# A change to a kernel

A Trainium2 kernel in raw Bass. Each change is traced through the code before it is run; then its result is given, and at the end why.

## The inputs

From the reference program:

~~~python
kernel_name = 'mk_flamingo_gated_d1_seqx_r4_439fe1'
~~~

The reference program's inputs, by name, type and shape:

~~~text
x: float32 [8, 256, 512]
ctx_2048: float32 [8, 256, 512]
g_xattn: float32 [1]
g_ffn: float32 [1]
L0_xattn_Wq: float32 [1024, 512]
L0_xattn_Wk: float32 [512, 128]
L0_xattn_Wv: float32 [512, 128]
L0_xattn_Wsk: float32 [512, 128]
L0_xattn_Wsv: float32 [512, 128]
L0_xattn_Wo: float32 [512, 512]
L0_ffn_w_router: float32 [512, 128]
L0_ffn_w_gate: float32 [512, 2048]
L0_ffn_w_up: float32 [512, 2048]
L0_ffn_w_down: float32 [256, 512]
L0_ffn_amplitudes: float32 [128, 8, 2]
L0_ffn_expert_scale: float32 [128]
L0_ffn_shared_w_gate: float32 [512, 512]
L0_ffn_shared_w_up: float32 [512, 512]
L0_ffn_shared_w_down: float32 [512, 512]
~~~

## The kernel

This version passes the check below. Parts that the changes do not touch are left out, as marked.

~~~python
from contextlib import ExitStack
import numpy as np
import concourse.bass as bass
from concourse import mybir
ALU = mybir.AluOpType
ACT = mybir.ActivationFunctionType
AX = mybir.AxisListType
F32 = mybir.dt.float32
F32R = mybir.dt.float32r
P = 128
B, T, HID = 8, 256, 512
H, HK = 32, 8
G = H // HK
# ... lines 14 to 16 left out
HQ = W // 2
HC = HID // P
TB = T // P
# ... lines 20 to 32 left out
NG = 4
# ... lines 34 to 57 left out
SPILLED = B - 4
LAG = 18
# ... lines 60 to 68 stand in the diff
EARLY_STATS = (11, 13)
# ... lines 70 to 84 stand in the diff
def due(n, offset, first=0):
    b, rest = divmod(n - offset, UNITS)
    return b if rest == 0 and first <= b < B else None
def queries_due(n, r, part, after=0):
    if n == EARLY_Q[r][part] + after:
        return 1
    return due(n, Q_PROJ[r][part] + after, 2)
def stats_due(n, t):
    return 2 if n == EARLY_STATS[t] else due(n, STATS[t], 3)
# ... lines 94 to 103 left out
def x1_roots_slot(b):
    return wo_slots(b, 1)[-1] + (3 if b < B - 1 else 2)
def x_turn_slot(b, t):
    return (62, 63)[t] if b == B - 1 else (87, 91)[t] if b == SPILLED else (73, 77)[t]
def x_split_slot(b, t):
    return x_turn_slot(b, t) + 1 if b >= SPILLED and b != SPILLED + 1 else TURN_X[t] + 1
def wo_due(n, t, part):
    found = [b for b in range(B - 1) if b * UNITS + wo_slots(b, t)[part] == n]
    return found[0] if found else None
def batch_at(n, slot, first=0):
    found = [b for b in range(first, B) if b * UNITS + slot(b) == n]
    return found[0] if found else None
TILES_S = [(0, 0), (0, 1), (1, 0), (1, 1), (0, 2), (1, 2), (0, 3), (1, 3)] + [(n, t) for n in (2, 3) for t in range(4)]
ROUTED, ROUTER_PIECES = NG - 1, 6
LOAD_ROUTER, SPLIT_ROUTER, LAST_ROUTER = -12, (-6, -5), 34
ROUTER_AT = {s: divmod(i, ROUTER_PIECES) for i, s in enumerate((0, 3, 4, 5, 6, 7, 9, 11, 12, 13, 14, 15, 16, 17, 19, 20, 21, 22))}
ROUTED_AT = {max(s for s in ROUTER_AT if ROUTER_AT[s][0] == q) + 1: q for q in range(ROUTED)}
# ... lines 121 to 130 left out
def projections():
    order = [("k", 0, 0), ("v", 0, 0)] + [("q", 0, r) for r in range(G)] + [("k", 1, 0), ("q", 1, 0), ("q", 1, 1)]
    for n in range(SLOTS):
        jobs = [("k", due(n, K_PROJ[0], 2), 0)] + [("q", queries_due(n, i, 0), i) for i in range(G)]
        jobs += [("v", due(n, V_PROJ[0], 1), 0)]
        jobs += [("wo", batch_at(n, lambda b: wo_slots(b, t)[0]), t) for t in range(TB)]
        order += [job for job in jobs if job[1] is not None]
    return {job: n for n, job in enumerate(order)}
def turns():
    order = [("prep", b, t) for b in range(2) for t in range(TB)]
    for n in range(SLOTS):
        jobs = [("prep", due(n, PREP[t], 2), t) for t in range(TB)] + [("turn_v", due(n, TURN_V), 0)]
        jobs += [("x", batch_at(n, lambda b: x_turn_slot(b, t), B - 2), t) for t in range(TB)]
        jobs += [("logits", 0 if n - END in LOGITS_AT else None, LOGITS_AT.get(n - END))]
        order += [job for job in jobs if job[1] is not None]
    return {job: n for n, job in enumerate(order)}
def moves():
    order = []
    for n in range(SLOTS):
        order += [job for job in (("x", due(n, MOVE_X)), ("prep", due(n, MOVE_PREP, 2))) if job[1] is not None and job not in BY_TENSOR]
    return {job: n for n, job in enumerate(order)}
def build(nc, a, out):
    ctx = ExitStack()
    base = -(-nc.sbuf_base // 64) * 64
    KIB = 1024
# ... lines 156 to 162 left out
    def little(name, shape, dt=F32):
        n = int(np.prod(shape[1:])) * 4
# ... lines 165 to 168 left out
    AT = {h: at(f"actT_{h}", (48 + n * 8) * KIB, [P, 2 * HC, T], F32R) for n, h in enumerate(("hi", "lo"))}
# ... lines 170 to 174 left out
    XN = at("xn_rows", 144 * KIB, [P, TB, HID])
# ... lines 176 to 186 left out
    X1 = at("x1_rows", 201 * KIB, [P, TB, HID])
    X1N = at("x1_normal", 208 * KIB, [P, TB, HID])
    XQ = at("row_quarters", 212 * KIB, [P, 4, TB, P])
# ... lines 190 to 253 left out
    ctx_first, ctx_in, x_in, x1_in = sem("ctx_first"), sem("ctx_in"), sem("x_in"), sem("x1_in")
# ... lines 255 to 259 left out
    stats_done, rstd_done, xn_done = sem("stats_done"), sem("rstd_done"), sem("xn_done")
    prep_t, prep_hi = sem("prep_t"), sem("prep_hi")
    q_mm, k_mm, v_mm, q_hi, k_hi = sem("q_mm"), sem("k_mm"), sem("v_mm"), sem("q_hi"), sem("k_hi")
    pj_done, turn_done = sem("pj_done"), sem("turn_done")
# ... lines 264 to 271 left out
    oT_hi, oT_lo, wo_mm, x1_ag, x1_rt, x1_n = (
        sem("oT_hi"), sem("oT_lo"), sem("wo_mm"), sem("x1_ag"), sem("x1_rt"), sem("x1_n"))
    xT_mm, xT_hi, x1_kept, xT_kept = sem("xT_mm"), sem("xT_hi"), sem("x1_kept"), sem("xT_kept")
    xT_in = [sem(f"xT_in{q}") for q in range(SPILLED // 2)]
    quarters_in, quarters_out, x_split = sem("quarters_in"), sem("quarters_out"), sem("x_split")
# ... lines 277 to 291 left out
    c_in = [sem("c_in0"), sem("c_in1")]
# ... lines 293 to 299 stand in the diff
    kv_d = [a[f"L0_xattn_{n}"].rearrange("(c p) n -> p c n", p=P) for n in ("Wsk", "Wk", "Wsv", "Wv")]
# ... lines 301 to 327 left out
    JOBS, TURNS, MOVES = projections(), turns(), moves()
# ... lines 329 to 332 left out
    def place(*job):
        return FIRST_BANKS[job] if job in FIRST_BANKS else PJ[:, JOBS[job] % 2, :]
    def turn_place(*job):
        kind, b, t = job
        if job == LAST_TURN:
            return PJ[:, len(JOBS) % 2, :]
        if kind == "prep" and b < 2 and t == 1:
            return (PJ[:, 0, :], FIRST_BANKS["k", 0, 0])[b]
        return PT_
    def passed(*job):
# ... lines 343 to 350 stand in the diff
        return slice(None), slice(HC, 2 * HC), slice(t * P, (t + 1) * P)
# ... lines 352 to 366 left out
    def chunks(v):
        return v.rearrange("p (c n) -> p c n", c=HC)
    def xT_place(h, b, t):
        if b < SPILLED:
            return XS[h][:, :, t * P:(t + 1) * P] if h == "hi" else XS[h][:, t]
        return XT[h][:, b, :, t * P:(t + 1) * P]
    def kept_loads(q):
        return 32 * min(2, SPILLED - 2 * q)
# ... lines 375 to 395 left out
    PART_JOBS = {job: n + 1 for n, job in enumerate(
# ... lines 397 to 412 left out
    def quarter(n, row, col):
        return raw[:, (EXPERT + n) % 2, col, row * HH * P:(row + 1) * HH * P]
    def w_source(n, w):
        return {B11: quarter(n, 0, 0), B21: quarter(n, 1, 0), B22: quarter(n, 1, 1)}.get(w, TS[:, max(w - T1, 0), :])
# ... lines 417 to 422 left out
    def _(sp):
        sp.dma_start(CTX[ctx_half(0)], ctx_t[:, 0, 0:HH]).then_inc(ctx_first, 16)
        sp.dma_start(CTX[ctx_half(1)], ctx_t[:, 0, HH:HC]).then_inc(ctx_in, 16)
        def weight(n):
# ... lines 427 to 430 left out
            if len(src.shape) == 3:
# ... lines 432 to 441 stand in the diff
            sp.dma_start(CTX[:], ctx_t[:, b]).then_inc(ctx_in, 16)
        def keep_k(b):
            if b == 0:
                sp.wait_ge(k_hi, 1)
            for j, (_, part) in enumerate(PASSES):
                if b > 0 or part == "lo":
                    sp.wait_ge(pj_done, passed("k", b, 0))
                sp.dma_start(k_kept_d[b % 2, :, j], K[part][:].rearrange("p j w s -> p (j w s)").bitcast(F32)
                             ).then_inc(k_kept, 16)
        def keep_q(b):
            sp.wait_ge(pj_done, passed("q", b, G - 1))
# ... lines 453 to 469 left out
        def stack_q_first(g):
            sp.wait_ge(pj_done, passed("q", 0, G - 1))
            wait_rows(sp, g)
            stack_q_direct(0, g, stack_in[g])
        def stack_q(b, g):
            sp.wait_ge(st_mm, (b - 1) * UNITS + NB * (g + 1))
            if straight(b):
                sp.wait_ge(pj_done, passed("q", b, G - 1))
                stack_q_direct(b, g, q_in[g])
                return
# ... lines 480 to 490 stand in the diff
            for dst, src in zip(raw_places(idx), (first, second)):
                sp.dma_start(dst.rearrange("p (c n) -> p c n", c=src.shape[1]), src).then_inc(raw_in[idx % 2], 16)
        def load_shared(n):
            load(SHARED + n, cols(a["L0_ffn_shared_w_gate"], n), cols(a["L0_ffn_shared_w_up"], n))
# ... lines 495 to 503 stand in the diff
        for n in range(FIRST_O, len(halves)):
# ... lines 505 to 511 left out
        for n in range(SLOTS):
# ... lines 513 to 518 left out
            b = due(n, KEEP_K, 2)
# ... lines 520 to 524 left out
            for g in range(HK):
                b = due(n, STACKED[g], 1)
                if b is not None:
                    stack_k(b, g)
                    stack_q(b, g)
            b = due(n, LOAD_ROWS, 3)
# ... lines 531 to 540 stand in the diff
                    sp.wait_ge(x1_n, TB * b)
                    sp.wait_ge(x1_kept, 16 * TB * b)
                else:
                    sp.wait_ge(prep_t, 2 * TB)
                sp.dma_start(X1[:], x_t[:, b]).then_inc(x1_in, 16)
            for t in range(TB):
                b = batch_at(n, lambda b: wo_slots(b, t)[-1] + 2)
# ... lines 548 to 557 stand in the diff
                sp.dma_start(xT_kept_d[b, 0].rearrange("p c n -> p (c n)"),
                             XS["hi"][:].rearrange("p c n -> p (c n)").bitcast(F32)).then_inc(xT_kept, 16)
# ... lines 560 to 566 left out
            if s == LOAD_ROUTER:
                sp.wait_ge(turn_done, passed("prep", B - 1, TB - 1))
                router = cols(a["L0_ffn_w_router"], 0)
                load(0, router[:, 0:2], router[:, 2:4])
            if s in XT_AT:
                m, j = XT_AT[s]
                sp.wait_ge(pj_done, passed("v", B - 1, 0) if j else passed("q", B - 1, G - 1))
# ... lines 574 to 591 left out
        for e in range(2):
            load(EXPERT + e, cols(a["L0_ffn_w_gate"], e), cols(a["L0_ffn_w_up"], e))
# ... lines 594 to 637 left out
    def _(pool):
# ... lines 639 to 667 left out
        def ctx_low(b, j):
            pool.wait_ge(ctx_hi, 2 * b + j + 1)
            pool.tensor_tensor(AT["lo"][ctx_half(j)], CTX[ctx_half(j)], AT["hi"][ctx_half(j)].bitcast(F32),
                               ALU.subtract).then_inc(ctx_lo, 1)
# ... lines 672 to 677 left out
        def o_low(p):
            c = p % HC
            pool.wait_ge(oT_hi, p + 1)
            pool.tensor_tensor(OT["lo"][:, :, c, :], OR[p % 2][:].rearrange("p (t n) -> p t n", t=TB),
                               OT["hi"][:, :, c, :].bitcast(F32), ALU.subtract).then_inc(oT_lo, 1)
        def normalise(b):
            for t in range(TB):
                n = b * TB + t
                pool.wait_ge(rstd_done, b + 2)
                pool.tensor_scalar(XN[:, t, :], XN[:, t, :], mv[:, n, 0:1], rstd[:, n:n + 1],
                                   ALU.subtract, ALU.mult).then_inc(xn_done, 1)
        def x1_normalise(b, t):
            if b == B - 1:
                pool.wait_ge(xT_mm, TB)
            elif b >= 1:
                pool.wait_ge(x_split, TB * b)
            elif t == 0:
                for g in range(HK):
                    pool.wait_ge(q_in[g], q_loads(1))
            if 1 <= b <= SPILLED:
                pool.wait_ge(xT_kept, 48 * b)
            n = b * TB + t
            pool.wait_ge(x1_rt, b + 1)
            dst, src = X1N[:, t, :], X1[:, t, :]
            if b >= B - 2:
                dst = dst.rearrange("p (j q f) -> p q j f", j=HC, q=4)
# ... lines 704 to 713 stand in the diff
                               ALU.subtract).then_inc(weights_pool, 1)
        def split_lo(idx):
            pool.wait_ge(w_hi, min(idx, EXPERT) * 2 + 2)
            for src, hi, lo in zip(raw_places(idx), split_places("hi", idx), split_places("lo", idx)):
                pool.tensor_tensor(lo, src, hi.bitcast(F32), ALU.subtract).then_inc(w_lo, 1)
        def difference(i):
# ... lines 720 to 722 left out
            link(pool.tensor_tensor(s3, v("a11", "hi"), v("a21", "hi"), ALU.subtract))
            link(pool.tensor_tensor(s3, s3, v("a11", "lo"), ALU.add))
            pool.tensor_tensor(s3, s3, v("a21", "lo"), ALU.subtract).then_inc(s_raw, 1)
            pool.wait_ge(s_raw, 2 * i + 1)
            link(pool.tensor_tensor(s2, v("a22", "hi"), s3, ALU.subtract))
            pool.tensor_tensor(s2, s2, v("a22", "lo"), ALU.add).then_inc(s_raw, 1)
        def first_difference():
            pool.wait_ge(st_mm, END)
            pool.wait_ge(xT_in[0], kept_loads(0))
            pool.wait_ge(x_split, TB * (SPILLED + 2))
            difference(0)
        pool.memset(VA[:, 0], 1.0).then_inc(ones_set, 1)
        pool.memset(VA[:, 1:NB], 1.0).then_inc(ones_set, 1)
        pool.memset(half[:], -0.5).then_inc(ones_set, 1)
# ... lines 737 to 744 left out
        for n in range(SLOTS):
            for j in range(2):
                b = due(n, CTX_LOW[j], 2)
# ... lines 748 to 755 left out
            b = batch_at(n, x1_roots_slot)
# ... lines 757 to 763 left out
            for t in range(TB):
                b = batch_at(n, lambda b: x1_roots_slot(b) + (2 * t + 2 if b < B - 1 else 0))
                if b is not None:
                    x1_normalise(b, t)
# ... lines 768 to 777 stand in the diff
            if s == 28:
# ... lines 779 to 784 left out
        def sum_low(name, i):
# ... lines 786 to 788 left out
            pool.tensor_tensor(operand(name, "lo", c, g), two(R[SLOT[name, i]][:]), operand(name, "hi", c, g).bitcast(F32),
                               ALU.subtract).then_inc(s_lo, 1)
# ... lines 791 to 801 left out
        def sum4(i):
# ... lines 803 to 806 left out
            link(pool.tensor_tensor(dst, v("a12", "hi"), v("s2", "hi"), ALU.subtract))
            link(pool.tensor_tensor(dst, dst, v("a12", "lo"), ALU.add))
            pool.tensor_tensor(dst, dst, v("s2", "lo"), ALU.subtract).then_inc(s4_raw, 1)
        def weight_sums(n):
# ... lines 811 to 819 left out
            pool.tensor_tensor(t4, quarter(n, 1, 0), t2, ALU.subtract).then_inc(t_sums, 1)
        def weight_low(n, ws):
            for w in ws:
                pool.wait_ge(e_hi, 7 * n + W_ORDER.index(w) + 1)
                pool.tensor_tensor(WS[n % 2]["lo"][:, w, :], w_source(n, w), WS[n % 2]["hi"][:, w, :].bitcast(F32),
                                   ALU.subtract).then_inc(e_lo, 1)
# ... lines 826 to 840 left out
        pool.wait_ge(turn_done, len(TURNS))
# ... lines 842 to 867 left out
        for u in range(UNITS_E):
# ... lines 869 to 873 left out
            elif g == 0:
# ... lines 875 to 879 left out
    def _(act):
        def weights_high(n):
            act.wait_ge(stage_in[n % 8], 16 * (n // 8 + 1))
            act.activation(halves[n][1]["hi"], staged(n), ACT.Copy).then_inc(weights_hi, 1)
        def rows_out(g):
            if g == 0:
                act.wait_ge(consts_in, 48)
            act.activation(KS[:, g].rearrange("p i v w s -> p i (v w) s"),
                           key_rows[:].rearrange("p v w -> p (v w)").unsqueeze(1).unsqueeze(3).broadcast_to(
                               [P, NB, 2 * W, 2]),
                           ACT.Copy).then_inc(rows_act, 1)
            for r in range(G):
                act.activation(QS[:, g, :, :, r, :],
                               onehot[:].rearrange("p (f w) -> p f w", f=2).unsqueeze(1).broadcast_to([P, NB, 2, HQ]),
                               ACT.Copy, scale=slopes[:, g, r:r + 1]).then_inc(rows_act, 1)
# ... lines 895 to 899 left out
        def ctx_high(b, j):
            if b == 0:
                act.wait_ge((ctx_first, ctx_in)[j], 16)
            else:
                act.wait_ge(ctx_in, 16 * (b + 1))
# ... lines 905 to 916 stand in the diff
                act.wait_ge(k_kept, 16 * PARTS * b)
            act.activation(K["hi"][:].rearrange("p j w s -> p s (j w)"),
                           place("k", b, 0).rearrange("p (s n) -> p s n", s=2), ACT.Copy).then_inc(k_hi, 1)
        def q_high(b, r):
            if b == 2 and r == 0:
                first_stacked(act)
            elif b >= 3 and r == 0:
                act.wait_ge(q_kept, 16 * PARTS * (b - 2))
# ... lines 925 to 930 stand in the diff
        def stack_max(p):
# ... lines 932 to 944 left out
        def o_high(p):
# ... lines 946 to 949 left out
            elif c == 0:
                wait_split(act, len(halves) - 1)
            act.activation(OT["hi"][:, :, c, :], OR[p % 2][:].rearrange("p (t n) -> p t n", t=TB), ACT.Copy
                           ).then_inc(oT_hi, 1)
        def x_high(b, t):
            if b >= B - 2:
                act.wait_ge(xT_mm, TB * (b - B + 2) + t + 1)
            else:
                act.wait_ge(quarters_out, TB * MOVES["x", b] + t + 1)
            if b == SPILLED and t == 0:
                act.wait_ge(q_mm, G * B)
                act.wait_ge(v_mm, 2 * B)
            if t == 0 and 1 <= b < SPILLED:
                act.wait_ge(xT_kept, 48 * b)
            act.activation(xT_place("hi", b, t), chunks(turn_place("x", b, t) if b >= B - 2 else X1N[:, t, :]), ACT.Copy
                           ).then_inc(xT_hi, 1)
        def split_hi(idx, used=None):
            act.wait_ge(raw_in[idx % 2], (idx - idx % 2) * 16 + 32)
            if used:
                act.wait_ge(*used)
            for src, dst in zip(raw_places(idx), split_places("hi", idx)):
                act.activation(dst, src, ACT.Copy).then_inc(w_hi, 1)
        def logits_high(q):
            act.wait_ge(router_mm, q + 1)
            act.activation(logitsT[q][:], (PJ if q < ROUTED else PG)[:, q % 2, :], ACT.Copy).then_inc(logits_out, 1)
# ... lines 975 to 984 left out
        act.dma_start(chunks(staging(0)), halves[0][0]).then_inc(stage_in[0], 16)
# ... lines 986 to 1021 left out
        for n in range(SLOTS):
            for i in range(2):
                b = due(n, CTX_HIGH[i], 2)
                if b is not None:
                    ctx_high(b, i)
                b = due(n, PREP[i] + 1, 2)
                if b is not None:
                    prep_high(b, i)
            b = due(n, K_PROJ[2] + 1, 2)
# ... lines 1031 to 1036 left out
            for t in range(TB):
                b = batch_at(n, lambda b: x_split_slot(b, t))
                if b is not None:
                    x_high(b, t)
            if LAG <= n < END + LAG:
                exponentials(n - LAG)
# ... lines 1043 to 1048 stand in the diff
            if FIRST_O <= n - SPLIT_WO + FIRST_O < len(halves):
                weights_high(n - SPLIT_WO + FIRST_O)
# ... lines 1051 to 1057 left out
            if s == SPLIT_ROUTER[0]:
                split_hi(0, (xT_kept, 48 * SPILLED))
# ... lines 1060 to 1067 left out
            if n - END == LAST_ROUTER + 1:
                logits_high(ROUTED)
# ... lines 1070 to 1073 left out
        def sum_high(name, i):
# ... lines 1075 to 1078 left out
            act.activation(operand(name, "hi", c, g), two(R[SLOT[name, i]][:]), ACT.Copy).then_inc(s_hi, 1)
        def sum4_high(i):
            c, g = BLOCKS[i]
            act.wait_ge(s4_raw, i + 1)
            act.activation(operand("s4", "hi", c, g), two(TP[:, i // 2, i % 2, :]), ACT.Copy).then_inc(s4_hi, 1)
        def weight_high(n, ws):
            for w in ws:
                if w >= T1:
                    act.wait_ge(t_sums, n + 1)
                act.activation(WS[n % 2]["hi"][:, w, :], w_source(n, w), ACT.Copy).then_inc(e_hi, 1)
        def shared_hi(t):
# ... lines 1090 to 1092 left out
            act.activation(DL["hi"][:, t % 2], at_tile(hT, t), ACT.Copy).then_inc(sd_hi, 1)
# ... lines 1094 to 1113 left out
        def coeff_columns(q):
            act.wait_ge(coeff_t, q + 1)
            act.activation(coeffT[:, group_columns(q)], PC[q % 2], ACT.Copy).then_inc(coeff_out, 1)
        def coeff_rows():
            act.wait_ge(c_mm, 1)
            act.activation(cS, PC[NG % 2], ACT.Copy).then_inc(c_out, 1)
# ... lines 1120 to 1143 left out
        def pair_hi(i):
# ... lines 1145 to 1151 left out
            act.activation(pair_part("hi", i % 2), pair_rows(p), ACT.Copy).then_inc(d_hi, 1)
        def take(u, part, src, j):
            act.wait_ge(part_mm, multiplied(part, u))
            act.activation(TP[:, u % 2, j, :], src[:, u % 2, :], ACT.Copy).then_inc(taken, 1)
# ... lines 1156 to 1197 left out
    def _(dve):
# ... lines 1199 to 1203 left out
        def row_stats(b, t):
            if b == 1:
                dve.wait_ge(x1_in, 16)
            else:
                dve.wait_ge(x_in, 16 * max(b, 1))
# ... lines 1209 to 1211 left out
        def normalise(b, t):
# ... lines 1213 to 1215 left out
            rows = rows_of(b)[:, t, :]
            dve.tensor_scalar(rows, rows, mv[:, n, 0:1], rstd[:, n:n + 1],
                              ALU.subtract, ALU.mult).then_inc(xn_done, 1)
# ... lines 1219 to 1229 left out
        def weights_low(n):
            dve.wait_ge(weights_hi, n + 1)
            dve.tensor_tensor(halves[n][1]["lo"], staged(n), halves[n][1]["hi"].bitcast(F32),
                              ALU.subtract).then_inc(weights_dve, 1)
        def ctx_low(b, j):
            dve.wait_ge(ctx_hi, 2 * b + j + 1)
            dve.tensor_tensor(AT["lo"][ctx_half(j)], CTX[ctx_half(j)], AT["hi"][ctx_half(j)].bitcast(F32),
# ... lines 1237 to 1243 stand in the diff
            dve.tensor_tensor(K["lo"][:].rearrange("p j w s -> p s (j w)"),
                              place("k", b, 0).rearrange("p (s n) -> p s n", s=2),
                              K["hi"][:].bitcast(F32).rearrange("p j w s -> p s (j w)"), ALU.subtract
                              ).then_inc(pj_done, 1)
        def q_low(b, r):
            dve.wait_ge(q_hi, G * b + r + 1)
            dve.tensor_tensor(queries_of(b)["lo"][:, :, :, r, :].rearrange("p i f w -> p (i f) w"),
                              place("q", b, r)[:, 0:T].rearrange("p (c w) -> p c w", w=HQ),
                              queries_of(b)["hi"][:, :, :, r, :].rearrange("p i f w -> p (i f) w").bitcast(F32), ALU.subtract
                              ).then_inc(pj_done, 1)
        def v_out(b):
            dve.wait_ge(v_mm, 2 * (b + 1))
# ... lines 1256 to 1259 left out
        def v_turned_out(b):
# ... lines 1261 to 1263 left out
            dve.tensor_copy(VA[:, :, :, 0:D], turn_place("turn_v", b, 0).rearrange(
                "p (j g d) -> p j g d", j=NB, g=HK)).then_inc(turn_done, 1)
# ... lines 1266 to 1273 left out
        def max_halves(p):
# ... lines 1275 to 1279 left out
            dve.tensor_tensor(NMH[:, p % 2, 1], both, NMH[:, p % 2, 0].bitcast(F32), ALU.subtract).then_inc(nm_lo, 1)
# ... lines 1281 to 1293 left out
        def residual(b, t):
# ... lines 1295 to 1297 left out
            dve.wait_ge(x1_in, 16 * (b + 2))
            dve.wait_ge(wo_mm, n + 1)
            dve.scalar_tensor_tensor(out=X1[:, t, :], in0=place("wo", b, t), scalar=tg[:, 0:1],
                                     in1=X1[:, t, :], op0=ALU.mult, op1=ALU.add).then_inc(pj_done, 1)
        def x1_row_stats(b, t):
            n = b * TB + t
            dve.wait_ge(pj_done, passed("wo", b, t))
            link(dve.bn_stats(x1_stats[:, n, :], X1[:, t, :]))
            dve.bn_aggr(x1_mv[:, n, :], x1_stats[:, n, :]).then_inc(x1_ag, 1)
        def turn_quarters(rows, t, job):
            dve.wait_ge(quarters_in, 64 * (MOVES[job] + 1))
            dve.transpose(turned_tokens(rows[:, t, :]), XQ[:, :, t, :].rearrange("p b (c f) -> p b c f", c=HC)
# ... lines 1310 to 1317 stand in the diff
            return dve.tensor_tensor(dst, up_bank(q), SG[:, q % 2, :], ALU.mult).then_inc(prod_done, 1)
        def logits_rows(q):
            dve.wait_ge(logits_t, q + 1)
            ins = dve.tensor_copy(PR_[:, q * 4:(q + 1) * 4, 0:E], PT_.rearrange("p (t e) -> p t e", e=E))
            if q < ROUTED:
                ins.then_inc(turn_done, 1)
# ... lines 1324 to 1365 left out
        for n in range(SLOTS):
# ... lines 1367 to 1376 left out
            p = pair_due(n, O_BACK)
# ... lines 1378 to 1386 stand in the diff
            b = due(n, K_PROJ[2] + 1, 2)
# ... lines 1388 to 1393 left out
            b = due(n, V_PROJ[2] + 1, 1)
            if b is not None:
                v_out(b)
            b = due(n, TURN_V + 1)
            if b is not None:
                v_turned_out(b)
            for t in range(TB):
                b = batch_at(n, lambda b: wo_slots(b, t)[-1] + 2)
                if b is not None and b < B - 1:
                    x1_row_stats(b, t)
                b = batch_at(n, lambda b: wo_slots(b, t)[-1] + 1)
                if b is not None:
                    residual(b, t)
                    if b == B - 1:
                        x1_row_stats(b, t)
# ... lines 1409 to 1416 stand in the diff
                if b is not None:
# ... lines 1418 to 1436 left out
        def top_experts(step):
            w = per_tile
            if step == 0:
                dve.wait_ge(turn_done, len(TURNS))
                link(dve.tensor_reduce(w["row_max"][:], probs, AX.X, ALU.max))
            elif step == 1:
                dve.tensor_tensor(probs, probs, over(w["row_max"][:]), ALU.subtract).then_inc(shifted, 1)
            elif step == 4:
# ... lines 1445 to 1447 left out
            elif step == 5:
                link(dve.tensor_tensor(probs, probs, over(w["row_inv"][:]), ALU.mult))
            elif step in (6, 7):
# ... lines 1451 to 1454 left out
            elif step == 8:
# ... lines 1456 to 1469 left out
        def shared_lo(t):
            dve.wait_ge(sd_hi, t + 1)
            dve.tensor_tensor(DL["lo"][:, t % 2], at_tile(hT, t), DL["hi"][:, t % 2].bitcast(F32),
                              ALU.subtract).then_inc(sd_lo, 1)
# ... lines 1474 to 1491 left out
        def sum4_low(i):
# ... lines 1493 to 1496 left out
            dve.tensor_tensor(operand("s4", "lo", c, g), two(TP[:, i // 2, i % 2, :]), operand("s4", "hi", c, g).bitcast(F32),
                              ALU.subtract).then_inc(s4_lo, 1)
# ... lines 1499 to 1545 left out
        def pair_lo(i):
            dve.wait_ge(d_hi, i + 1)
            dve.tensor_tensor(pair_part("lo", i % 2), pair_rows(PAIR_ORDER[i]), pair_part("hi", i % 2).bitcast(F32),
                              ALU.subtract).then_inc(d_lo, 1)
# ... lines 1550 to 1578 left out
    def _(pe):
        def product(out, stat, mov, cs, before=None):
# ... lines 1581 to 1604 left out
        def take_turn(*job):
            kind, b, t = job
            if kind == "prep" and b < 2 and t == 1:
                if b == 1:
                    pe.wait_ge(pj_done, passed("k", 0, 0))
            elif job == LAST_TURN:
                pe.wait_ge(pj_done, passed("wo", B - 1, 0))
            elif TURNS[job] >= 1:
                pe.wait_ge(turn_done, TURNS[job])
            return turn_place(*job)
        def prep(b, t):
            dst = take_turn("prep", b, t)
            if b + t == 0:
                pe.wait_ge(ident_in, 16)
            pe.wait_ge(xn_done, TB * b + t + 1)
            for c in range(HC):
                ins = pe.transpose(dst[:, c * P:(c + 1) * P], rows_of(b)[:, t, c * P:(c + 1) * P], ident[:])
            ins.then_inc(prep_t, 1)
        def keys_values(job, b, src, steps=range(HC * PARTS)):
            dst = place(job, b, 0)
            m = 0 if job == "k" else 2
            if b == 0 and steps[0] == 0:
                wait_split(pe, HALF_K[src] if job == "k" else HALF_V[src])
            for i in steps:
                c, (w, x) = i // PARTS, PASSES[i % PARTS]
                if i == 0 and src == 0 and (job, b) == ("k", 1):
                    pe.wait_ge(turn_done, passed("prep", 0, TB - 1))
# ... lines 1632 to 1635 left out
                elif job == "k" and src == 1 and i == 0:
                    pe.wait_ge(turn_done, passed("prep", b, TB - 1))
                ins = pe.matmul(dst[:, src * T:(src + 1) * T], WKV[w][:, m + src, c, :], AT[x][:, src * HC + c, :],
                                start=i == 0, stop=i == HC * PARTS - 1, skip_group_check=True)
            if i == HC * PARTS - 1 and job == "v":
                ins.then_inc(v_mm, 1)
# ... lines 1642 to 1664 left out
        def turn_v(b):
            dst = take_turn("turn_v", b, 0)
            pe.wait_ge(pj_done, passed("v", b, 0))
# ... lines 1668 to 1707 left out
        def times_v(p):
            b = p // (HK // 2)
            pe.wait_ge(turn_done, passed("turn_v", b, 0))
# ... lines 1711 to 1730 left out
        def banks_back(b):
            if b == B - 2:
                pe.wait_ge(logits_out, ROUTED)
            elif b == B - 1:
                pe.wait_ge(prod_done, IN_PJ)
        def turn_x(b, t):
            dst = take_turn("x", b, t)
            pe.wait_ge(x1_n, TB * b + t + 1)
            for c in range(HC):
                ins = pe.transpose(dst[:, c * P:(c + 1) * P], X1N[:, t, c * P:(c + 1) * P], ident[:])
            ins.then_inc(xT_mm, 1)
# ... lines 1742 to 1745 left out
        def router(q, part, pieces):
            if part == 0:
                if q == 0:
                    pe.wait_ge(w_lo, 2)
                if q < TB:
                    pe.wait_ge(pj_done, passed("wo", B - 3, q))
                if q == 2:
                    pe.wait_ge(logits_out, 1)
                if q < SPILLED // 2:
                    pe.wait_ge(xT_in[q], kept_loads(q))
                elif q < ROUTED:
                    pe.wait_ge(x_split, TB * 2 * (q + 1))
                else:
                    pe.wait_ge(turn_done, passed("x", B - 1, TB - 1))
                if q == ROUTED:
                    pe.wait_ge(silu_done, FIRST_TILES)
            ins = third((PJ if q < ROUTED else PG)[:, q % 2, :], lambda h, c: WR[h][:, c * P:(c + 1) * P], tokens(q), HC, part,
                        pieces)
# ... lines 1764 to 1778 left out
        def up(q, part=None):
            n, t = TILES_S[q]
            if part in (0, None):
                pe.wait_ge(w_lo, 2 * (SHARED + n) + 2)
                if q < TB:
                    pe.wait_ge(pj_done, passed("wo", B - 2, q))
# ... lines 1785 to 1792 left out
        def turn_logits(q):
            pe.wait_ge(logits_out, q + 1)
            if q < ROUTED:
                take_turn("logits", 0, q)
            else:
                pe.wait_ge(turn_done, len(TURNS))
# ... lines 1799 to 1804 left out
        for t in range(TB):
            prep(0, t)
# ... lines 1807 to 1811 left out
        for t in range(TB):
            prep(1, t)
# ... lines 1814 to 1816 left out
        for n in range(SLOTS):
# ... lines 1818 to 1823 left out
            if p is not None:
# ... lines 1825 to 1830 stand in the diff
            for t in range(TB):
                b = batch_at(n, lambda b: x_turn_slot(b, t))
                if b is not None and b >= B - 2:
                    turn_x(b, t)
            if n < PIECES:
                queries(1, 1, n, PIECES)
            for part in range(3):
                b = due(n, K_PROJ[part], 2)
# ... lines 1839 to 1844 left out
                b = due(n, V_PROJ[part], 1)
# ... lines 1846 to 1872 left out
            if n - END == LAST_ROUTER:
                router(ROUTED, 0, 1)
# ... lines 1875 to 1967 left out
def constants():
    w = np.arange(W)
    slope = np.float32(4.0) * np.power(np.float32(2.0), np.float32(-8.0) * np.arange(H, dtype=np.float32) / np.float32(H))
    def top_bits(v):
        m, e = np.frexp(v)
        return np.ldexp(np.trunc(m * 256) / 256, e).astype(np.float32)
# ... lines 1974 to 1976 left out
    onehot, per_head = np.zeros((P, W), np.float32), np.zeros((P, H), np.float32)
    onehot[:W] = np.eye(W)
# ... lines 1979 to 1981 left out
    keys = np.zeros((P, 2, W), np.float32)
    for v in range(2):
        back = W * (1 - v)
        rel = w[None, :] - back - w[:, None]
        keys[:W, v] = np.where((rel <= 0) & (rel > -W), rel, MASKED)
        keys[FINE:FINE + 2, v] = w - back
        keys[TOP:TOP + 2, v] = 1.0
    return {
        "identity": np.eye(P, dtype=np.float32),
# ... lines 1991 to 1994 left out
def kernel(**inputs):
# ... lines 1996 to 1999 left out
    heads = inputs["L0_xattn_Wo"].reshape(HK // 2, 2, G, D, HID)
    inputs["L0_xattn_Wo"] = np.asarray(heads).transpose(0, 2, 1, 3, 4).reshape(HID, HID)
    turned = np.arange(HID).reshape(4, HC, HQ).transpose(1, 0, 2).reshape(HID)
# ... lines 2003 to 2009 stand in the diff
        v = np.ascontiguousarray(v)
# ... lines 2011 to 2015 left out
~~~

## The check

Each version is built for the chip and then run in the instruction-level simulator with its race detector on. The run must end, and the outputs must be finite and agree with the reference within bounds. A version can fail by a data race, a semaphore race, a deadlock, NaN or inf, wrong values, a read of memory that it has not written, or a refusal by the build. The simulator fills memory that was never written with NaN and refuses most reads of bytes that still belong to an earlier tile.

## Change 1, to the kernel above

~~~diff
--- before.py
+++ after.py
@@ -60,9 +60,9 @@
 PAIR = 2 * NB
 MAX_HALVES, NM_TURN, STACK_MAX = PAIR, PAIR + 1, PAIR + 2
 PV, O_TURN, O_BACK, O_HIGH = LAG + PAIR, LAG + PAIR + 1, LAG + PAIR + 3, LAG + PAIR + 4
-LOAD_ROWS, STATS = -66, (-56, -55)
+LOAD_ROWS, STATS = -61, (-51, -50)
 CTX_HIGH, CTX_LOW = (-42, -41), (-36, -36)
-PREP, K_PROJ, V_PROJ = (-39, -37), (-33, -32, -31), (-12, -11, -10)
+PREP, K_PROJ, V_PROJ = (-41, -37), (-33, -32, -31), (-12, -11, -10)
 Q_PROJ = ((-29, -28, -27), (-26, -25, -24), (-21, -20, -18), (-17, -16, -15))
 EARLY_Q = ((-1, -1, 7), (-1, -1, 8), (9, 10, 11), (12, 13, 14))
 PIECES = 8
@@ -70,15 +70,15 @@
 KEEP_K = K_PROJ[2] + 2
 TURN_V, TIMES_WO, LAST_WO = 19, ((56, 57, 59), (60, 61, 62)), ((56,), (59,))
 LATER_WO = ((57, 59, 60), (61, 62, 63))
-LOAD_X1, KEEP_X = 42, 81
+LOAD_X1, KEEP_X = 42, 84
 STACKED = tuple(NB * g + LAG + NB - UNITS for g in range(HK))
 SPLIT_WO = 12
 FIRST_STACK, WARM = 16 * (1 + PARTS), 7
 TANH, LOAD_GATES = 54, 44
 XT_AT = {-13: (0, 0), -12: (1, 0), -11: (2, 0), -9: (0, 1), -8: (1, 1), -5: (2, 1), -4: (3, 0), -1: (3, 1)}
-TURNED_ROWS = ("L0_ffn_w_router", "L0_ffn_w_gate", "L0_ffn_w_up", "L0_ffn_shared_w_gate", "L0_ffn_shared_w_up", "L0_xattn_Wq", "L0_xattn_Wk", "L0_xattn_Wv")
+TURNED_ROWS = ("L0_ffn_w_router", "L0_ffn_w_gate", "L0_ffn_w_up", "L0_ffn_shared_w_gate", "L0_ffn_shared_w_up")
 MOVE_PREP, TURN_PREP = -44, (-39, -38)
-MOVE_X, TURN_X = 71, (76, 77)
+MOVE_X, TURN_X = 71, (78, 79)
 BY_TENSOR = [("x", B - 2), ("x", B - 1)]
 END = B * UNITS
 SLOTS = END + UNITS + 6
@@ -293,7 +293,6 @@
     sd_hi, sd_lo, sd_mm, sd_out = sem("sd_hi"), sem("sd_lo"), sem("sd_mm"), sem("sd_out")
     d_hi, d_lo, d_mm, d_out, stored = sem("d_hi"), sem("d_lo"), sem("d_mm"), sem("d_out"), sem("stored")
     x_t = a["x"].rearrange("b (t p) d -> p b t d", p=P)
-    first_t = a["x_first"].rearrange("b (t p) d -> p b t d", p=P)
     ctx_t = a["ctx_2048"].rearrange("b p c n -> p b c n")
     wq_d = a["L0_xattn_Wq"].rearrange("(c p) n -> p c n", p=P)
     wo_d = a["L0_xattn_Wo"].rearrange("(c p) n -> p c n", p=P)
@@ -343,8 +342,6 @@
         return (JOBS[job] if job in JOBS else TURNS[job]) + 1
     def turned_tokens(rows):
         return rows.rearrange("p (c t b) -> p b c t", c=HC, b=4)
-    def turned_rows(b, t):
-        return turn_place("prep", b, t) if b < 2 else XN[:, t, :]
     def rows_of(b):
         return X1 if b == 1 else XN
     def tile_columns(t):
@@ -432,10 +429,7 @@
                 dst = chunks(dst)
             sp.dma_start(dst, src).then_inc(stage_in[n % 8], 16)
         def load_x(b):
-            if b > 2:
-                sp.wait_ge(turn_done, passed("prep", b - 1, TB - 1))
-            else:
-                sp.wait_ge(prep_t, TB)
+            sp.wait_ge(prep_t, TB * b if b > 2 else TB)
             sp.dma_start(XN[:], x_t[:, b]).then_inc(x_in, 16)
         def load_ctx(b):
             sp.wait_ge(ctx_lo, 2 * b)
@@ -480,11 +474,6 @@
             sp.wait_ge(q_kept, 16 * PARTS * (b - 1))
             sp.dma_start(QS[DATA:FINE, g].rearrange("p i f r w -> p (i f r w)").bitcast(F32),
                          q_kept_d[b % 2, g].rearrange("j d n -> (j d) n")).then_inc(q_in[g], 16)
-        def quarters(rows, job):
-            if MOVES[job] >= 1:
-                sp.wait_ge(quarters_out, TB * MOVES[job])
-            for q in range(4):
-                sp.dma_start(XQ[32 * q:32 * (q + 1)], rows[:, :, q * P:(q + 1) * P]).then_inc(quarters_in, 16)
         def load(idx, first, second):
             if 2 <= idx < EXPERT + 2:
                 sp.wait_ge(w_lo, (idx - 1) * 2)
@@ -495,9 +484,9 @@
         for n in range(1, FIRST_O):
             weight(n)
             if n == 2:
-                sp.dma_start(XN[:], first_t[:, 0]).then_inc(x_in, 16)
+                sp.dma_start(XN[:], x_t[:, 0]).then_inc(x_in, 16)
             if n == 9:
-                sp.dma_start(X1[:], first_t[:, 1]).then_inc(x1_in, 16)
+                sp.dma_start(X1[:], x_t[:, 1]).then_inc(x1_in, 16)
         load_ctx(1)
         load_x(2)
         keep_k(0)
@@ -531,10 +520,6 @@
             if b is not None:
                 load_x(b)
                 load_ctx(b)
-            b = due(n, MOVE_PREP, 2)
-            if b is not None:
-                sp.wait_ge(xn_done, TB * (b + 1))
-                quarters(XN, ("prep", b))
             b = due(n, LOAD_X1)
             if b is not None:
                 if b >= 1:
@@ -548,10 +533,6 @@
                 if b is not None:
                     sp.wait_ge(pj_done, passed("wo", b, t))
                     sp.dma_start(x1_kept_d[:, b, t], X1[:, t, :]).then_inc(x1_kept, 16)
-            b = due(n, MOVE_X)
-            if b is not None and b < B - 2:
-                sp.wait_ge(x1_n, TB * (b + 1))
-                quarters(X1N, ("x", b))
             b = due(n, KEEP_X)
             if b is not None and b < SPILLED:
                 sp.wait_ge(x_split, TB * (b + 1))
@@ -704,10 +685,6 @@
                 src = src.rearrange("p (q j f) -> p q j f", j=HC, q=4)
             pool.tensor_scalar(dst, src, x1_mv[:, n, 0:1], x1_rstd[:, n:n + 1],
                                ALU.subtract, ALU.mult).then_inc(x1_n, 1)
-        def x_low(b, t):
-            pool.wait_ge(xT_hi, TB * b + t + 1)
-            pool.tensor_tensor(xT_place("lo", b, t), chunks(X1N[:, t, :]), xT_place("hi", b, t).bitcast(F32),
-                               ALU.subtract).then_inc(x_split, 1)
         def weights_low(n):
             pool.wait_ge(weights_hi, n + 1)
             pool.tensor_tensor(halves[n][1]["lo"], staged(n), halves[n][1]["hi"].bitcast(F32),
@@ -768,10 +745,6 @@
             p = split_due(n)
             if p is not None:
                 o_low(p)
-            for t in range(TB):
-                b = batch_at(n - 1, lambda b: x_split_slot(b, t))
-                if b is not None and b < B - 2:
-                    x_low(b, t)
             s = n - (END - UNITS)
             if s == SPLIT_ROUTER[1]:
                 split_lo(0)
@@ -905,12 +878,8 @@
                 act.wait_ge(v_mm, 2 * b - 1)
             act.activation(AT["hi"][ctx_half(j)], CTX[ctx_half(j)], ACT.Copy).then_inc(ctx_hi, 1)
         def prep_high(b, t):
-            if b < 2:
-                act.wait_ge(prep_t, TB * b + t + 1)
-            else:
-                act.wait_ge(quarters_out, TB * MOVES["prep", b] + t + 1)
-                act.wait_ge(v_mm, 2 * b)
-            act.activation(AT["hi"][tile_columns(t)], chunks(turned_rows(b, t)), ACT.Copy).then_inc(prep_hi, 1)
+            act.wait_ge(prep_t, TB * b + t + 1)
+            act.activation(AT["hi"][tile_columns(t)], chunks(turn_place("prep", b, t)), ACT.Copy).then_inc(prep_hi, 1)
         def k_high(b):
             act.wait_ge(k_mm, b + 1)
             if b >= 1:
@@ -925,6 +894,14 @@
             act.wait_ge(q_mm, G * b + r + 1)
             act.activation(queries_of(b)["hi"][:, :, :, r, :].rearrange("p i f w -> p (i f) w"),
                            place("q", b, r)[:, 0:T].rearrange("p (c w) -> p c w", w=HQ), ACT.Copy).then_inc(q_hi, 1)
+        def quarter(rows, q, job):
+            if q == 0 and MOVES[job] >= 1:
+                act.wait_ge(quarters_out, TB * MOVES[job])
+            if q == 0 and job[0] == "x":
+                act.wait_ge(x1_n, TB * (job[1] + 1))
+            elif q == 0:
+                act.wait_ge(xn_done, TB * (job[1] + 1))
+            act.dma_start(XQ[32 * q:32 * (q + 1)], rows[:, :, q * P:(q + 1) * P]).then_inc(quarters_in, 16)
         def max_out(n):
             act.wait_ge(nm_t, n + 1)
             act.activation(NMT[:, n % 4, :], PM, ACT.Copy).then_inc(nm_out, 1)
@@ -1043,6 +1020,10 @@
             p = pair_due(n, NM_TURN)
             if p is not None:
                 max_out(p)
+            for q in range(4):
+                b = due(n, MOVE_X + q)
+                if b is not None and b < B - 2:
+                    quarter(X1N, q, ("x", b))
             p = pair_due(n, STACK_MAX)
             if p is not None:
                 stack_max(p)
@@ -1237,7 +1218,7 @@
                               ALU.subtract).then_inc(ctx_lo, 1)
         def prep_low(b, t):
             dve.wait_ge(prep_hi, TB * b + t + 1)
-            dve.tensor_tensor(AT["lo"][tile_columns(t)], chunks(turned_rows(b, t)),
+            dve.tensor_tensor(AT["lo"][tile_columns(t)], chunks(turn_place("prep", b, t)),
                               AT["hi"][tile_columns(t)].bitcast(F32), ALU.subtract).then_inc(turn_done, 1)
         def k_low(b):
             dve.wait_ge(k_hi, b + 1)
@@ -1310,8 +1291,9 @@
                           ).then_inc(quarters_out, 1)
         def x_low(b, t):
             dve.wait_ge(xT_hi, TB * b + t + 1)
-            dve.tensor_tensor(xT_place("lo", b, t), chunks(turn_place("x", b, t)),
-                              xT_place("hi", b, t).bitcast(F32), ALU.subtract).then_inc(turn_done, 1)
+            dve.tensor_tensor(xT_place("lo", b, t), chunks(turn_place("x", b, t) if b >= B - 2 else X1N[:, t, :]),
+                              xT_place("hi", b, t).bitcast(F32), ALU.subtract
+                              ).then_inc(turn_done if b >= B - 2 else x_split, 1)
         def times(q, dst):
             dve.wait_ge(silu_done, q + 1)
             dve.wait_ge(up_mm, q + 1)
@@ -1378,9 +1360,6 @@
             if p is not None:
                 o_back_turn(p)
             for t in range(TB):
-                b = due(n, TURN_PREP[t], 2)
-                if b is not None:
-                    turn_quarters(XN, t, ("prep", b))
                 b = due(n, PREP[t] + 1, 2)
                 if b is not None:
                     prep_low(b, t)
@@ -1409,8 +1388,8 @@
                 b = due(n, TURN_X[t])
                 if b is not None and b < B - 2:
                     turn_quarters(X1N, t, ("x", b))
-                b = batch_at(n - 1, lambda b: x_turn_slot(b, t))
-                if b is not None and b >= B - 2:
+                b = batch_at(n - 1, lambda b: x_split_slot(b, t) - (b >= B - 2))
+                if b is not None:
                     x_low(b, t)
             for t in range(TB):
                 b = stats_due(n, t)
@@ -1825,6 +1804,10 @@
                 turn_max(p)
             if LAG <= n < END + LAG:
                 scores_turned(n - LAG)
+            for t in range(TB):
+                b = due(n, PREP[t], 2)
+                if b is not None:
+                    prep(b, t)
             b = due(n, TURN_V)
             if b is not None:
                 turn_v(b)
@@ -2003,7 +1986,6 @@
     for name in TURNED_ROWS:
         rows = np.asarray(inputs[name])
         inputs[name] = np.concatenate([rows[:len(rows) - HID], rows[len(rows) - HID:][turned]])
-    inputs["x_first"] = np.asarray(inputs["x"])[:2, :, turned]
     ctx = np.asarray(inputs["ctx_2048"]).transpose(0, 2, 1).reshape(B, HC, P, T)
     inputs["ctx_2048"] = ctx.transpose(0, 2, 1, 3)
     for name, v in {**inputs, **constants()}.items():
~~~

### Trace

1. Hunks in order.
- Constants: `LOAD_ROWS`, `STATS`, `PREP`, `KEEP_X`, `TURN_X` shift. `TURNED_ROWS` loses Wq, Wk and Wv. `MOVE_PREP`, `TURN_PREP`, `MOVE_X` and `BY_TENSOR` stay.
- `first_t` and `turned_rows` go; batches 0 and 1 load from `x_t` into XN and X1.
- SP: `load_x` now waits on `prep_t` instead of `turn_done`; `quarters` and both its calls (prep and x) go.
- Pool: `x_low` and its call go.
- ACT: `prep_high` waits only on `prep_t` and reads `turn_place`; new `quarter` (XQ, `quarters_in`, waits on `quarters_out`); new calls at `MOVE_X + q`.
- DVE: `prep_low` reads `turn_place`; `x_low` covers all batches and increments `x_split` or `turn_done`; the prep `turn_quarters` call goes; the `x_low` slot expression changes.
- PE: `prep(b, t)` is called in the slot loop for b >= 2, with PT_ and `prep_t`.
- Host: `x_first` goes.

2. The size of UNITS. `st_mm` is waited at `(b - 1) * UNITS + NB * (g + 1)`, with g up to 7. VA is turned from 512 columns as `(j g d)` with g=8, and d = 512/32 = 16 if D is HID/H, which gives NB=4 and UNITS=32. The defining line is left out, so conclusions below are tested against other values as well where it matters.

3. Layout of rows. Before, batches were permuted within the 512 features, and Wq, Wk, Wv were permuted to match. After, x is natural, the PE transposes columns `c * P:(c + 1) * P` into chunk c, and the weights are natural (`(c p) n -> p c n`). Does any user of the turned order remain on this path? The residual uses `x_t` in natural order both times, and the FFN weights stay turned for X1N, whose quarter path remains. The layouts agree.

4. PE prep for b >= 2. `turn_place("prep", b, t)` gives PT_ for b >= 2. `take_turn` waits `turn_done >= TURNS[job]`, and `turns()` already lists these jobs at `PREP[t]`. With UNITS=32, prep(2,0) is at slot 23 and prep(2,1) at 27; `prep_low` runs at 24 and 28 and increments `turn_done`. The second turn of PT_ therefore waits for the first's DVE read. DVE reads PT_ after `prep_hi`, which is after ACT's read, so the two readers do not overlap. `turn_v` is at residue 19 and its copy at 20, in the same order as in `turns()`. This closes on `pe.wait_ge(turn_done, TURNS[job])`.

5. XN reuse. `load_x(3)` waits `prep_t >= TB * 3`... the line reads `TB * b`, so 6: preps 0, 1 and 2 are finished, each tile incrementing by one on its last transpose. Batch 2's readers of XN are now only the PE transposes (the reads of XN rows in ACT's `prep_high`, in DVE's `prep_low` and in SP's `quarters` are gone), and they are covered. For b=2 the wait is TB, so batch 0's transposes are done; batch 1 lives in X1. `LOAD_X1` waits `prep_t >= 2 * TB`, which covers X1.

6. The wait removed from `prep_high`: `act.wait_ge(v_mm, 2 * b)` protected `AT["hi"]` row columns from the V projection of batch b-1. Can ACT now overwrite them early? V_PROJ ends at offset -10 of batch b-1, which is -42 relative to b; prep starts at -41. For b=2 that is slot 22 against slot 23. The Q projections of b-1 end at -15-32 = -47, and early queries end at slot 14. The transposes are issued on the PE behind those matmuls, and the Trainium skill states that MATMULs start and complete in program order (TensorE page). Thus `prep_t` at TB*b+t+1 implies the projection has read AT. `prep_low` follows `prep_hi`. This closes.

7. The quarters path for x. SP used to issue both kinds of move; now ACT issues only the x kind. The numbering is `MOVES`, built by `moves()`: `for job in (("x", due(n, MOVE_X)), ("prep", due(n, MOVE_PREP, 2))) if job[1] is not None and job not in BY_TENSOR`. `MOVE_PREP = -44` and `BY_TENSOR` hold only context lines, so prep jobs are still numbered. Does anything still perform them?
- `quarters(XN, ("prep", b))` is removed from SP; the added ACT loop calls only `quarter(X1N, q, ("x", b))`.
- `turn_quarters(XN, t, ("prep", b))` is removed from DVE; only `turn_quarters(X1N, t, ("x", b))` is left.
- The left-out lines are common to both versions, and a second prep move there would have miscounted the passing version.

8. The numbers. Prep jobs sit at 32b-44: 20, 52, 84, 116, 148, 180 for b=2..7. x jobs sit at 71+32b: 71, 103, 135, 167, 199, 231 for b=0..5. The order is prep2=0, prep3=1, x0=2, prep4=3, x1=4, prep5=5, x2=6.
- Before, at x0, `quarters_out` had reached 4 through prep2 and prep3.
- After, at slot 71, `quarter(X1N, 0, ("x", 0))` sees `MOVES[job] >= 1`, so `act.wait_ge(quarters_out, TB * MOVES[job])` is a wait for 4.
- `quarters_out` is incremented only at the end of `turn_quarters`, at slots 78 and 79 for x0. It first waits `quarters_in >= 64 * (MOVES[job] + 1)` = 192.
- `quarters_in` is incremented only by the DMA after ACT's wait: four of 16 each per job, 64 in all for x0.

Both counts are 0 at that point. ACT waits for DVE and DVE for ACT. Even with the ACT wait passed, 64 would never reach 192.

9. Does another UNITS save it? With UNITS=64, x0 (71) comes before prep2 (84), so x0=0 passes and leaves `quarters_out` at 2. x1 at 135 has index 2 and waits for 4, and only x0's 2 increments exist. The stall only moves to x1. Any value for which some prep job is ordered before some x job stalls, since the skipped prep never counts.

10. Remaining places. `x_low` on DVE waits `xT_hi`, reads X1N in SBUF and increments `x_split` for b < B-2; KEEP_X and the Pool waits use the same totals, two per batch. The slot `x_split_slot - (b >= B - 2)` gives `x_turn_slot` again for b >= B-2, as before. ACT issuing a plain f32 DMA is a hardware-descriptor DMA and legal per the Trainium skill (DMA page). The final partial order of XQ writes is never reached.

11. Weighing. The PE prep path, the XN reuse and the dropped `v_mm` wait all close. The stale `MOVES` numbering is certain on every schedule: ACT stops at the first or second x move, `x_high` and everything after it never run, and no output is completed. No earlier race was found before that slot. The forecast is a deadlock between ACT's `quarters_out` wait and DVE's `quarters_in` wait.

Verdict before the run: it deadlocks (chance of passing: 3 in 100).

### Result

The version deadlocked.

~~~text
DeadlockException: Deadlock detected!
simulate(): machine quiescent with 43 timeline(s) still parked — deadlock:
  core 0 I-1202: parked on SemWait { wait: SyncWait { sync_type: semaphore, id: 170, ant_name: Some("inv_done"), wait_mode: sem_ge_imm, wait_value: Some(7), wait_reg: None }, receive_overhead_ns: 8 }
  core 0 I-2490: parked on SemWait { wait: SyncWait { sync_type: semaphore, id: 186, ant_name: Some("quarters_out"), wait_mode: sem_ge_imm, wait_value: Some(4), wait_reg: None }, receive_overhead_ns: 4 }
  core 0 I-436: parked on SemWait { wait: SyncWait { sync_type: semaphore, id: 166, ant_name: Some("st_mm"), wait_mode: sem_ge_imm, wait_value: Some(60), wait_reg: None }, receive_overhead_ns: 0 }
  core 0 I-4486: parked on SemWait { wait: SyncWait { sync_type: semaphore, id: 133, ant_name: Some("q_hi"), wait_mode: sem_ge_imm, wait_value: Some(14), wait_reg: None }, receive_overhead_ns: 7 }
  core 0 I-7774: parked on SemWait { wait: SyncWait { sync_type: semaphore, id: 167, ant_name: Some("exp_done"), wait_mode: sem_ge_imm, wait_value: Some(56), wait_reg: None }, receive_overhead_ns: 29 }
[cut]
~~~

## Trying a fix

Step 8 found it: I-2490, parked on `quarters_out` at 4, is ACT's wait of `TB * MOVES["x", 0]` with the index 2 that the unperformed prep moves leave. The message is cut after five entries. The numbering in `moves()`, read by every waiter, must drop those jobs.

~~~diff
--- before.py
+++ after.py
@@ -148,5 +148,5 @@
     order = []
     for n in range(SLOTS):
-        order += [job for job in (("x", due(n, MOVE_X)), ("prep", due(n, MOVE_PREP, 2))) if job[1] is not None and job not in BY_TENSOR]
+        order += [job for job in (("x", due(n, MOVE_X)),) if job[1] is not None and job not in BY_TENSOR]
     return {job: n for n, job in enumerate(order)}
 def build(nc, a, out):
~~~

Batches 0 to 5 get indices 0 to 5, so ACT, DVE and `x_high` count only the moves performed: `quarters_in` rises by 64 and `quarters_out` by 2 for each. No printed line looks up a prep job in `MOVES` any longer. The x moves and the later slots now run for the first time, so a hidden order or race fault remains possible, as does a left-out use of a prep index; the printed waits close. Chance of passing: 86 in 100.

The patched version deadlocked.

~~~text
DeadlockException: Deadlock detected!
simulate(): machine quiescent with 19 timeline(s) still parked — deadlock:
  Core 0: PE waits for DVE, DVE waits for PE.
  Core 0: PE is stuck at I-10651 (Matmult, kernel.py:1572): x_split (Sem187) is 11 and must be >= 12. 
~~~

### A second try, on top of the first

The first fault is gone: x moves now run through batch 5, and one it hid shows. `x_split` at 11 of 12 lacks one increment, likely batch 5's second `x_low`. PE's 12 is `TB * 2 * (q + 1)` for router group 2, whose first piece sits at 16 in `ROUTER_AT`. With UNITS likely 32 and the left-out router call likely counting from `END - UNITS`, that is slot 240. The change's `TURN_X` of 79 puts that `x_low` at 160 + 79 + 2 = 241, behind DVE waits that PE serves after the router. Before, 77 gave 239. The last split must precede slot 240. Restoring (76, 77) does that, still after the ACT moves at 71 to 74; moving router pieces would also move `ROUTED_AT`.

~~~diff
--- before.py
+++ after.py
@@ -79,5 +79,5 @@
 TURNED_ROWS = ("L0_ffn_w_router", "L0_ffn_w_gate", "L0_ffn_w_up", "L0_ffn_shared_w_gate", "L0_ffn_shared_w_up")
 MOVE_PREP, TURN_PREP = -44, (-39, -38)
-MOVE_X, TURN_X = 71, (78, 79)
+MOVE_X, TURN_X = 71, (76, 77)
 BY_TENSOR = [("x", B - 2), ("x", B - 1)]
 END = B * UNITS
~~~

Batch 5's `x_low` calls move to slots 238 and 239, ahead of the router at 240, so twelve increments no longer need that router. `quarters_in` is still served by ACT moves ending at 74, two slots before DVE's first wait, and `KEEP_X` at 84 still follows. The counts are unchanged. Left-out slots that share DVE or ACT, and the tail that has not yet run, hold the remaining risk. Chance of passing: 82 in 100.

The patched version passed the check.

The run confirms both edits together in the simulator, not on a chip; `TURN_X` was not run alone. They cure both faults. The first try's "the printed waits close" was false: PE's printed `x_split` wait did not. UNITS and the router's slot base were guesses at left-out lines. Given up is the change's later `TURN_X`; `MOVE_PREP` and `TURN_PREP` remain, neither with a use in printed lines, and could be cleaned up. The second message names no DVE instruction, so the DVE wait that held back the last split is inferred; a last split before slot 240 is enough, but the runs do not show that it is necessary. The second try's remark on `ROUTED_AT` was too broad: that table follows only the last piece of each group, so moving the first piece of group 2 alone would leave it unchanged.

## Why change 1 failed

The deciding rule is arithmetic in the code: a semaphore cannot reach a count whose increments are missing or all come behind the wait. The twelve increments of `quarters_out` that remain all stand behind ACT's wait for 4. In the earlier passing kernel preps 2 and 3 really moved and supplied the count that x 0 waits for. A chip would hang too.

The second fault is one of order alone: the count is right, but the last increment stands behind a wait in its own engine's order that the waiting engine has yet to serve. Two engines that each run in program order then hold each other. Before the change, Pool made these increments; through `xT_hi` and `quarters_out` they still needed DVE's turns, but with UNITS = 32 those stood at slots 236 and 237 for batch 5, likely ahead of the router's slot. The change moved `x_low` to DVE and moved the turns later, and the table of router pieces kept its slots. The last split can come earlier or the router piece later; the patch does the first.

The trace in hindsight. The forecast of a deadlock was right, and steps 7 and 8 decided it. The pair of waits that steps 8 and 11 name is likely not the one that the run stopped on: the parked `q_hi` value 14 fits DVE's `q_low(3, 1)`, as 4 * 3 + 2, likely at slot 73 and so before DVE's `quarters_in` wait at 78. It needs a `q_high` that stands behind ACT's parked wait. Step 5 calls the PE transposes the only readers of XN; DVE's `row_stats` and Pool's printed `normalise` read it too, but `normalise` comes after those statistics and the transposes wait for its `xn_done`, so the conclusion holds. Step 10 checked the totals of `x_split` against `KEEP_X` and the Pool waits, but not the slot of the router's wait on PE, where the second fault lay. Step 2 took UNITS = 32 by deduction because its line is left out. The parked `st_mm` value 60 fits it, as 32 + 4 * 7, and so does the second message, whose missing increment falls one slot after the router's on that value. That the first stall falls at the first x move rests on that deduction. The closings of steps 4 to 6 on PT_, XN and AT were not proved by the first run; the patched version passed with those lines in place, in the simulator only.

To carry over. When a change removes one kind of job from a path whose semaphore targets come from a job-order table such as `MOVES`, check that the table no longer numbers those jobs, and recompute the first wait against the increments that remain. When it moves an increment to a later slot or another engine, check the slot of every wait on that semaphore too, and the waits that stand before the increment on its engine.
